# A change to a kernel

A Trainium2 kernel in raw Bass. Each change is traced through the code before it is run; then its result is given, and at the end why.

## The inputs

From the reference program:

~~~python
kernel_name = 'mk_sandwich_d1_jaxref_r8_1482c4'
_drawn_inputs = setup_inputs
def setup_inputs(seed: int=0):
    np.random.seed(seed)
    _w = jnp.asarray
    def _L0_attn_setup():
        import jax, jax.numpy as jnp
        import numpy as np
        B, N, E = (2, 256, 256)
        H, D = (16, 128)
        BASE = 10000.0
        def rope(t, offset=0):
            d = t.shape[-1]
            pos = jnp.arange(t.shape[1], dtype=jnp.float32) + offset
            inv = BASE ** (-jnp.arange(0, d, 2, dtype=jnp.float32) / d)
            ang = pos[:, None] * inv[None, :]
            cos = jnp.cos(ang)[None, :, None, :]
            sin = jnp.sin(ang)[None, :, None, :]
            t1, t2 = (t[..., :d // 2], t[..., d // 2:])
            return jnp.concatenate([t1 * cos - t2 * sin, t2 * cos + t1 * sin], axis=-1)
        key = jax.random.key(seed)
        ks = jax.random.split(key, 6)
        s = lambda k, shape, fan: jax.random.normal(k, shape, jnp.float32) / np.sqrt(fan)
        return {'x': jax.random.normal(ks[0], (B, N, E), jnp.float32), 'Wq': s(ks[1], (H * D, E), E), 'Wkv': s(ks[2], (2 * D, E), E), 'Wkvh': s(ks[3], (2 * H, E), E), 'Wg': s(ks[4], (2 * H, E), E), 'Wout': s(ks[5], (E, H * D), H * D)}
    _L0_attn_in = _L0_attn_setup()
    def _L0_ffn_setup():
        import jax, jax.numpy as jnp
        import numpy as np
        GROUP_SIZE = 64
        def ternary_quant(w_fp32, g=GROUP_SIZE):
            w = w_fp32.astype(jnp.bfloat16)
            w_g = w.reshape(-1, g)
            scale = jnp.clip(jnp.mean(jnp.abs(w_g), axis=-1, keepdims=True), 1e-08, None)
            q = jnp.clip(jnp.round(w_g / scale), -1, 1)
            w_hat = (q * scale).reshape(w.shape)
            return w + jax.lax.stop_gradient(w_hat - w)
        def rms_norm(x):
            eps = jnp.finfo(x.dtype).eps.astype(jnp.float32)
            xf = x.astype(jnp.float32)
            inv = jax.lax.rsqrt(jnp.mean(xf * xf, axis=-1, keepdims=True) + eps)
            return (xf * inv).astype(x.dtype)
        key = jax.random.key(seed)
        k1, k2, k3 = jax.random.split(key, 3)
        B, S, D = (2, 256, 256)
        H = 4 * D
        x = jax.random.normal(k1, (B, S, D), dtype=jnp.float32).astype(jnp.bfloat16)
        w_gate_up = jax.random.normal(k2, (2 * H, D), dtype=jnp.float32) * 0.02
        w_proj = jax.random.normal(k3, (D, H), dtype=jnp.float32) * 0.02
        return {'x': x, 'w_gate_up': w_gate_up, 'w_proj': w_proj}
    _L0_ffn_in = _L0_ffn_setup()
    _d = {'L0_attn_x': _L0_attn_in['x'], 'L0_attn_Wq': _L0_attn_in['Wq'], 'L0_attn_Wkv': _L0_attn_in['Wkv'], 'L0_attn_Wkvh': _L0_attn_in['Wkvh'], 'L0_attn_Wg': _L0_attn_in['Wg'], 'L0_attn_Wout': _L0_attn_in['Wout'], 'L0_ffn_w_gate_up': _L0_ffn_in['w_gate_up'], 'L0_ffn_w_proj': _L0_ffn_in['w_proj']}
    _x0 = _d['L0_attn_x']
    _d['L0_attn_x'] = jax.random.normal(jax.random.fold_in(jax.random.key(seed), 1), (16, 256, 256), dtype=_x0.dtype)
    del _x0
    return _d
def setup_inputs(seed=0):
    import zlib
    import numpy as np
    out = dict(_drawn_inputs(seed))
    spreads = {}
    factors = {}
    for name, (base, spread) in spreads.items():
        noise = np.random.default_rng([zlib.crc32(name.encode()), seed]).standard_normal(out[name].shape)
        drawn = base * np.exp(spread * noise) if base else spread * noise
        out[name] = jnp.asarray(drawn.astype(out[name].dtype))
    for name, factor in factors.items():
        out[name] = (out[name] * factor).astype(out[name].dtype)
    return out
~~~

## The kernel

This version passes the check below. Parts that the changes do not touch are left out, as marked.

~~~python
from contextlib import ExitStack
import numpy as np
import concourse.bass as bass
from concourse import mybir
F32 = mybir.dt.float32
F32R = mybir.dt.float32r
BF16 = mybir.dt.bfloat16
ACT = mybir.ActivationFunctionType
ALU = mybir.AluOpType
AX = mybir.AxisListType
P = 128
BATCH, N, E = 16, 256, 256
# ... lines 13 to 16 left out
RMS_EPS = float(np.finfo(np.float32).eps)
ROPE_BASE = 10000.0
NT = N // P
ET = E // P
TILES = BATCH * NT
HP = 2
PAIRS = H // HP
STEPS = BATCH * PAIRS
FT = FF // P
MASKED = -1e30
ARENA = 15360
# ... lines 28 to 36 stand in the diff
TAIL = dict(copy=5, stats=7, invert=9, norm_a=11, norm_b=12, add=14)
TAIL_LAST = dict(copy=5, stats=6, invert=6, norm_a=7, norm_b=7, add=7)
FLAG = dict(stats=0, norm=0, turn=1, up=2, sum=3, down=3, z=3, out=4)
FDRAIN = FLAG["out"]
FLEAD = 8
UNIT0 = dict(stats=-4, invert=-3, norm_a=-2, norm_b=-1, turn=0, split=0, split_lo=1, up=PAIRS + 1, multiply=PAIRS + 2)
FSTART = PAIRS + 1
FC = 2
WSTEP = dict(cast=5, sum=6, scale=7, above=9, below=10, decide=14, sign=16, change=17, finish=18, turn=23, copy=23,
             store_chunk=23, next_load=13)
CHUNKS = 6
ROUND = 2 * PAIRS
ROWS_STEP = 1
# ... lines 50 to 52 left out
def sandwich_kernel(nc, x, wq, wkv, wkvh, wg, wout, wgu, wproj, rope, out):
    ctx = ExitStack()
    with ctx:
        def sb(name, shape, dt=F32):
            return ctx.enter_context(nc.sbuf_tensor(name, shape, dt))
        def sem(name):
            return ctx.enter_context(nc.semaphore(name))
# ... lines 60 to 74 left out
        eps = sb("eps", [P, 1])
# ... lines 76 to 111 left out
        xn = carve(NT, E)
# ... lines 113 to 124 left out
        keys = [carve(N) for _ in range(2)][::-1]
# ... lines 126 to 164 left out
        ln1_agg = small[:, 60:64].rearrange("p (t a) -> p t a", a=2)
        ln1_rstd = small[:, 64:66]
        ln2_stat = small[:, 66:78].rearrange("p (t a) -> p t a", a=6)
        ln2_agg = small[:, 78:82].rearrange("p (t a) -> p t a", a=2)
        ln2_rstd = small[:, 82:84]
        gate_mark = small[:, 84:86]
        ln1_minus, ln2_minus = small[:, 90:92], small[:, 92:94]
        ln1_bias, ln2_bias = small[:, 86:88], small[:, 88:90]
# ... lines 173 to 181 left out
        minus_one = small3[:, 48:50]
        z_square = small3[:, 52:54]
        rows_dram = nc.dram_tensor("w_rows", [CHUNKS + 1, P, FF], F32, kind="Internal").ap()
# ... lines 185 to 188 left out
        Q_BANK, O_BANK, Y_BANK, F_BANK = bank[0], bank[5], bank[6], bank[7]
# ... lines 190 to 192 left out
        by_rows = lambda rows, t: rows.rearrange("p t e -> p (t e)").rearrange("p (b k t c) -> p t k b c", b=4, k=ET, t=NT)[:, t]
        by_blocks = lambda x_tile: x_tile.rearrange("p (k b c) -> p k b c", k=ET, b=4)
        moved_in = moved[:, :].rearrange("p (a g c) -> p g a c", a=4, c=P // 4)
        turned_out = F_BANK.rearrange("p (g q a) -> p g a q", a=4, q=P // 4)
        consts = sem("consts")
        zeroed = sem("zeroed")
        tables_in = sem("tables_in")
        x_first, x_second, x_half, x_rest = (sem(f"x_{k}") for k in ("first", "second", "half", "rest"))
        w_in = {k: sem(f"w_in_{k}") for k in ("q0", "q1", "kv", "hg", "o")}
        w_turned, w_hi_done, w_lo_done = sem("w_turned"), sem("w_hi_done"), sem("w_lo_done")
# ... lines 203 to 209 stand in the diff
            sem(k) for k in ("gate_exp", "gate_one", "decay_done", "coef_done", "kvw_done", "cum_done"))
        v_ready, v_hi_done, v_lo_done, vh_turned, vh_copied = (
            sem(k) for k in ("v_ready", "v_hi_done", "v_lo_done", "vh_turned", "vh_copied"))
        v_made, v_taken = sem("v_made"), sem("v_taken")
        kh_stored, kh_spread = sem("kh_stored"), sem("kh_spread")
        y_copied, ln2_stats, ln2_aggr, ln2_eps, ln2_inv, ln2_biased = (
            sem(k) for k in ("y_copied", "ln2_stats", "ln2_aggr", "ln2_eps", "ln2_inv", "ln2_biased"))
        ln2_done, x1_done = sem("ln2_done"), sem("x1_done")
        ln1_neg, ln2_neg = sem("ln1_neg"), sem("ln2_neg")
        last_lo_done = sem("last_lo_done")
        q_ready, q_swapped, q_cosined, q_sined, q_roped = (
            sem(k) for k in ("q_ready", "q_swapped", "q_cosined", "q_sined", "q_roped"))
        kh_in = [sem(f"kh_in{i}") for i in range(4)]
        k_scaled = sem("k_scaled")
        s_ready, s_max, p_exp, p_inv, p_ready = (
            sem(k) for k in ("s_ready", "s_max", "p_exp", "p_inv", "p_ready"))
        pt_ready, pt_hi_done, pt_lo_done, o_ready, o_hi_done, o_lo_done, y_added = (
            sem(k) for k in ("pt_ready", "pt_hi_done", "pt_lo_done", "o_ready", "o_hi_done", "o_lo_done", "y_added"))
        wt_rows, wt_in, wt_stored, wt_back = (sem(f"wt_{k}") for k in ("rows", "in", "stored", "back"))
        wt_cast, wt_summed, wt_scaled, wt_above, wt_compared, wt_decided, wt_signed, wt_changed, wt_done, wt_turned, wt_copied = (
            sem(f"wt_{k}") for k in ("cast", "summed", "scaled", "above", "compared", "decided", "signed", "changed", "done",
                                     "turned", "copied"))
        wgu_placed, wpr_placed = sem("wgu_placed"), sem("wpr_placed")
        x2_moved = sem("x2_moved")
        x2_stats, x2_aggr, x2_eps, x2_neg, x2_inv, x2_biased, x2_norm, x2_turned, x2_hi_done, x2_lo_done = (
            sem(f"x2_{k}") for k in ("stats", "aggr", "eps", "neg", "inv", "biased", "norm", "turned", "hi_done",
                                     "lo_done"))
        gate_ready, up_ready, gate_silu, h_ready, h_squared, ht_hi_done, ht_lo_done = (
            sem(k) for k in ("gate_ready", "up_ready", "gate_silu", "h_ready", "h_squared", "ht_hi_done", "ht_lo_done"))
        h_added, h_summed, sum_ready, z_squares, z_floored, z_ready = (
            sem(k) for k in ("h_added", "h_summed", "sum_ready", "z_squares", "z_floored", "z_ready"))
        z_stats, z_aggr, z_eps, z_neg, z_inv, z_biased, z_norm, res_done = (
            sem(k) for k in ("z_stats", "z_aggr", "z_eps", "z_neg", "z_inv", "z_biased", "z_norm", "res_done"))
        tile_done = sem("tile_done")
        stored = [sem(f"stored{i}") for i in range(2)]
        block = ctx.enter_context(nc.Block())
        def at_least(eng, s, value):
            if not (isinstance(value, int) and value <= 0):
                eng.wait_ge(s, value)
# ... lines 249 to 253 left out
        def front_at(g0, s, stage):
            if g0 == 0 and FIRST.get(stage) == s:
                return PAIRS
            if g0 + 2 * PAIRS < STEPS and AHEAD.get(stage) == s:
                return g0 + 2 * PAIRS
            if 0 < g0 and g0 + PAIRS < STEPS and FRONT.get(stage) == s:
                return g0 + PAIRS
        def tail_at(g0, s, stage):
            if g0 == STEPS and TAIL_LAST[stage] == s:
                return g0 - PAIRS
            back = TAIL[stage] // PAIRS
            if TAIL[stage] % PAIRS == s and g0 >= (back + 1) * PAIRS and (g0 < STEPS or back):
                return g0 - (back + 1) * PAIRS
# ... lines 267 to 272 left out
        def chunks_turned(c0):
            return min(CHUNKS, max(0, (c0 - PAIRS - ROUND) // ROUND))
        def chunks_done(c0, of=1):
# ... lines 276 to 335 left out
        def _(sp):
# ... lines 337 to 370 left out
            def spread_blocks(rows, landed):
                flat = rows.rearrange("p t e -> p (t e)")
                for b in range(4):
                    sp.dma_start(moved[b * 32:(b + 1) * 32, :].rearrange("q (a g) -> q a g", a=4),
                                 flat[:, b * P:(b + 1) * P]).then_inc(landed, 16)
            def batch(g0, par, steps):
                for s in range(steps):
# ... lines 378 to 380 left out
                        for c in range(CHUNKS):
                            sp.dma_start(w_final[c], tern_dram[c]).then_inc(wt_back, 16)
                    c0 = front_at(g0, s, "store")
                    if c0 is not None:
# ... lines 385 to 395 stand in the diff
                        at_least(sp, k_ready, c0)
                        sp.dma_start(k_swap[0:D // 2, :], k_turned[D // 2:D, :]).then_inc(k_swapped, 16)
                        sp.dma_start(k_swap[D // 2:D, :], k_turned[0:D // 2, :]).then_inc(k_swapped, 16)
                    if isinstance(g0, int) and g0 == 0 and s >= ROWS_STEP and s < ROWS_STEP + CHUNKS:
                        c = min(1 + s - ROWS_STEP, CHUNKS - 1)
                        o, i_ = rows_dram[1 + s - ROWS_STEP], pr_rows[c - (CHUNKS - ET)] if c >= CHUNKS - ET else gu_rows[c]
                        if c < CHUNKS - ET:
                            o = o.rearrange("p (t e) -> p t e", e=E)
                        sp.dma_start(o, i_).then_inc(wt_rows, 16)
# ... lines 405 to 409 left out
                    if c0 is not None:
                        rows = rows_flat[bass.ds(address(c0 * (P * FF // ROUND) + P * FF // 2), P * FF)]
# ... lines 412 to 414 left out
                    if c0 is not None:
                        rows = tern_flat[bass.ds(address(c0 * (P * FF // 2 // ROUND) - P * FF // 4), P * FF // 2)]
                        sp.wait_ge(wt_copied, chunks_done(c0) + ROUND)
# ... lines 418 to 443 left out
        def _(pool):
# ... lines 445 to 447 left out
            nc.gpsimd.memset(eps[:, :], LN_EPS).then_inc(zeroed, 1)
            nc.gpsimd.memset(mask[:, :], 0.0).then_inc(zeroed, 1)
            nc.gpsimd.memset(minus_one, -1.0).then_inc(zeroed, 1)
            pool.wait_ge(zeroed, 6)
            for m in (ident, ident_bf):
                nc.gpsimd.affine_select(out=m[:, :], in_=m[:, :], compare_op=ALU.not_equal, fill=1.0, base=0,
                                        pattern=[[-1, P]], channel_multiplier=1).then_inc(consts, 1)
            masked_fill = pool.to_reg(MASKED)
# ... lines 456 to 466 stand in the diff
                pool.wait_ge(ln1_neg, c0 + PAIRS)
                nc.gpsimd.tensor_tensor(ln1_bias, ln1_minus, ln1_rstd, ALU.mult).then_inc(ln1_biased, PAIRS)
            def key_rope(c0, par):
                pool.wait_ge(k_swapped, (c0 + PAIRS) * 32 // PAIRS)
                pool.wait_ge(k_cos_done, c0 + PAIRS)
# ... lines 472 to 481 stand in the diff
                pool.wait_ge(ln2_neg, c0 + PAIRS)
                nc.gpsimd.tensor_tensor(ln2_bias, ln2_minus, ln2_rstd, ALU.mult).then_inc(ln2_biased, PAIRS)
            def residual(c0):
                pool.wait_ge(ln2_done, c0 + 2 * PAIRS)
                xs = x_tiles(c0)
                nc.gpsimd.tensor_tensor(xs, xs, y_norm, ALU.add).then_inc(x1_done, PAIRS)
            def queries_sin(g0, s):
                at = pair_at(g0, s, LAG["rope"])
                if at:
                    g, p, _ = at
                    swap, spread = q_swap[p % 2], sinq.unsqueeze(1).to_broadcast([P, HP, N])
                    pool.wait_ge(q_swapped, g + 1)
                    nc.gpsimd.tensor_tensor(swap, swap, spread, ALU.mult).then_inc(q_sined, 1)
            def queries_add(g0, s):
                at = pair_at(g0, s, LAG["rope"])
                if at:
# ... lines 498 to 501 left out
                    nc.gpsimd.tensor_tensor(q_rot[p % 2], q_cos[p % 2], q_swap[p % 2], ALU.add).then_inc(q_roped, 1)
            def scale_keys(g0, par, s):
                at = pair_at(g0, s, LAG["key"])
                if at:
# ... lines 506 to 512 left out
                    nc.gpsimd.tensor_tensor(k_head[p % 2], keys[par].unsqueeze(1).to_broadcast([P, HP, N]), kh_all[p % 4],
                                            ALU.mult).then_inc(k_scaled, 1)
            def normalise(g0, s):
                at = pair_at(g0, s, LAG["softmax"])
                if at:
# ... lines 518 to 521 left out
                    nc.gpsimd.tensor_tensor(tb, tb, r.unsqueeze(3).to_broadcast([P, HP, 3, P]), ALU.mult).then_inc(p_ready, 1)
            def weights_scale(g0, s):
                c0 = chunk_at(g0, s, "scale")
                if c0 is not None:
                    pool.wait_ge(wt_summed, chunks_done(c0))
                    nc.gpsimd.tensor_scalar(w_scale, w_sums, 1.0 / GROUP, 1e-8, ALU.mult, ALU.max).then_inc(wt_scaled, ROUND)
                    nc.gpsimd.tensor_scalar(w_half, w_sums, 0.5 / GROUP, 0.5e-8, ALU.mult, ALU.max)\
                        .then_inc(wt_scaled, ROUND)
                    nc.gpsimd.tensor_scalar(w_below, w_sums, -0.5 / GROUP, -0.5e-8, ALU.mult, ALU.min)\
                        .then_inc(wt_scaled, ROUND)
# ... lines 532 to 536 left out
            def invert_x2(u):
# ... lines 538 to 541 left out
                nc.gpsimd.tensor_tensor(x2_minus, x2_agg[:, :, 0], minus_one, ALU.mult).then_inc(x2_neg, 1)
# ... lines 543 to 546 left out
                nc.gpsimd.tensor_tensor(x2_bias, x2_minus, x2_rstd, ALU.mult).then_inc(x2_biased, 1)
            def invert_z(u, i):
# ... lines 549 to 551 left out
                nc.gpsimd.tensor_tensor(z_rstd, z_agg[:, :, 1], z_floor[i], ALU.add).then_inc(z_eps, 1)
                nc.gpsimd.tensor_tensor(z_minus, z_agg[:, :, 0], minus_one, ALU.mult).then_inc(z_neg, 1)
# ... lines 554 to 557 left out
                nc.gpsimd.tensor_tensor(z_bias, z_minus, z_rstd, ALU.mult).then_inc(z_biased, 1)
# ... lines 559 to 636 left out
        def _(pe):
# ... lines 638 to 646 left out
            def turn_weight(i):
# ... lines 648 to 666 left out
                for o, i_ in blocks:
                    n = i_.shape[0]
                    last = nc.tensor.transpose(o, i_, ident[0:n, 0:n])
                last.then_inc(w_turned, 1)
            def turn_x(c0, par):
                at_least(pe, vh_copied, c0)
                if c0 == 0:
                    for t in range(NT):
                        pe.wait_ge(ln1_done, (t + 1) * (PAIRS // NT))
                        for k in range(ET):
                            last = nc.tensor.transpose(FIRST_BANK[:, k * N + t * P:k * N + (t + 1) * P],
                                                       xn[:, t, k * P:(k + 1) * P], ident[:, :])
# ... lines 679 to 684 stand in the diff
                                                   xn[:, t, k * P:(k + 1) * P], ident[:, :])
                last.then_inc(xt_turned, PAIRS)
            def project_keys(c0, par):
                pe.wait_ge(xt_lo_done, c0 + PAIRS)
                xs = [(xt_hi[par][:, k, :], xt_lo[par][:, k, :]) for k in range(ET)]
                three_passes(F_BANK[:, 0:N], [(wkv_hi[:, k, 0:D], wkv_lo[:, k, 0:D], *xs[k]) for k in range(ET)])
                three_passes(F_BANK[:, N:2 * N], [(whg_hi[:, k, :], whg_lo[:, k, :], *xs[k]) for k in range(ET)])\
# ... lines 692 to 729 left out
            def turn_vh(c0, par):
                pe.wait_ge(cum_done, c0 + PAIRS)
                pe.wait_ge(v_lo_done, c0 + PAIRS)
# ... lines 733 to 773 left out
            def turn(g0, par, s):
# ... lines 775 to 850 left out
            def turn_x2(u, i):
                pe.wait_ge(x2_norm, u * NT + NT)
                at_least(pe, x2_lo_done, u)
                if u == 0:
                    pe.wait_ge(vh_copied, STEPS)
# ... lines 856 to 903 left out
            def batch(g0, par, steps):
                for s in range(steps):
# ... lines 906 to 917 left out
                    c0 = front_at(g0, s, "vh_late")
                    if c0 is not None:
                        turn_vh(c0, 1 - par)
                    c0 = front_at(g0, s, "keys")
# ... lines 922 to 928 left out
                        for i in later_turns(g0, s):
                            turn_weight(i)
                    if is_first(g0, s):
                        pe.wait_ge(q_swapped, 1)
# ... lines 933 to 939 stand in the diff
                        project_values(c0, 1 - par)
                    c0 = front_at(g0, s, "made")
                    if c0 is not None:
                        make_values(c0, 1 - par)
                    c0 = front_at(g0, s, "turned")
                    if c0 is not None:
                        turn_values(c0, 1 - par)
                    if first_unit_at(g0, s, "turn"):
# ... lines 948 to 958 left out
            turn_x(0, 0)
# ... lines 960 to 964 left out
        def _(act):
            def weight_hi(i):
                what, hi, _, b, _ = turns[i]
# ... lines 968 to 981 stand in the diff
                for t in tiles:
                    nc.scalar.activation(y_norm[:, t, :], y_sb[:, t, :], ACT.Identity, bias=ln2_bias[:, t:t + 1],
                                         scale=ln2_rstd[:, t:t + 1]).then_inc(ln2_done, PAIRS // NT)
            def split_x(c0, par):
                act.wait_ge(xt_turned, c0 + PAIRS)
                at_least(act, q_ready, c0 - PAIRS)
                nc.scalar.activation(xt_hi[par][:, :, :].rearrange("p k n -> p (k n)"), F_BANK if c0 else FIRST_BANK, ACT.Copy)\
                    .then_inc(xt_hi_done, PAIRS)
            def swap_first_keys():
                act.wait_ge(k_sin_done, PAIRS)
                nc.scalar.activation(k_swap[0:D // 2, :], k_turned[D // 2:D, :], ACT.Copy).then_inc(k_swapped, 16)
                nc.scalar.activation(k_swap[D // 2:D, :], k_turned[0:D // 2, :], ACT.Copy).then_inc(k_swapped, 16)
            def gates(c0):
                act.wait_ge(kg_ready, c0 + PAIRS)
                nc.scalar.activation(F_BANK[2 * H:4 * H, N:2 * N], F_BANK[2 * H:4 * H, N:2 * N], ACT.Exp, scale=-1.0)\
                    .then_inc(gate_exp, PAIRS)
            def values_hi(c0, par):
                act.wait_ge(v_ready, c0 + PAIRS)
                at_least(act, o_ready, c0 - PAIRS)
                nc.scalar.activation(vals_hi[par][:, :, :].rearrange("p t d -> p (t d)"),
                                     (F_BANK if c0 else FIRST_BANK)[:, 0:N], ACT.Copy)\
                    .then_inc(v_hi_done, PAIRS)
            def take_values(c0):
                act.wait_ge(v_made, c0 - PAIRS)
                at_least(act, v_ready, c0)
                nc.scalar.activation(v_flat, F_BANK[:, 0:N], ACT.Copy).then_inc(v_taken, PAIRS)
            def copy_y(c0):
                act.wait_ge(y_added, c0 + PAIRS)
                act.wait_ge(ln2_done, c0 + PAIRS)
                nc.scalar.activation(y_sb.rearrange("p t e -> p (t e)"), Y_BANK, ACT.Copy).then_inc(y_copied, PAIRS)
            def swap(g0, s):
                at = pair_at(g0, s, LAG["swap"])
                if at:
# ... lines 1015 to 1020 left out
                    nc.scalar.activation(flat[half:D, :], Q_BANK[0:half, :], ACT.Copy).then_inc(q_swapped, 1)
            def exponent(g0, s):
                at = pair_at(g0, s, LAG["softmax"])
                if at:
# ... lines 1025 to 1027 left out
                    for j in range(HP):
                        act.wait_ge(s_max, head_count(g, j))
                        nc.scalar.activation(tb[:, j, 0:2 * P], tb[:, j, 0:2 * P], ACT.Exp, scale=-1.0,
                                             bias=nmax[p % 4][:, 2 * j:2 * j + 1], accum_out=rsum[p % 4][:, 2 * j:2 * j + 1])
                        nc.scalar.activation(tb[:, j, 2 * P:3 * P], tb[:, j, 2 * P:3 * P], ACT.Exp, scale=-1.0,
                                             bias=nmax[p % 4][:, 2 * j + 1:2 * j + 2],
                                             accum_out=rsum[p % 4][:, 2 * j + 1:2 * j + 2]).then_inc(p_exp, 1)
            def split_pt(g0, par, s):
                at = pair_at(g0, s, LAG["turn"])
                if at:
# ... lines 1038 to 1040 left out
                    if p == 0:
                        act.wait_ge(vh_copied, (g0 - PAIRS if back else g0) + PAIRS)
                    for j in range(HP):
# ... lines 1044 to 1046 left out
                        nc.scalar.activation(pt_hi[p % 2][:, HP * N + j * P:HP * N + (j + 1) * P], b[:, N:N + P], ACT.Copy,
                                             scale=vh[:, 1, h:h + 1]).then_inc(pt_hi_done, 1)
            def split_o(g0, s):
                at = pair_at(g0, s, LAG["value"])
                if at:
# ... lines 1052 to 1054 left out
                    nc.scalar.activation(o_hi[p % 2].rearrange("p h n -> p (h n)"), O_BANK, ACT.Copy).then_inc(o_hi_done, 1)
            def weights_cast(g0, s):
                c0 = chunk_at(g0, s, "cast")
                if c0 is not None:
                    act.wait_ge(wt_in, chunks_done(c0))
                    at_least(act, wt_done, chunks_done(c0) - ROUND)
                    nc.scalar.activation(w_bf, w_stage, ACT.Copy).then_inc(wt_cast, ROUND)
            def weights_copy(g0, s):
                c0 = chunk_at(g0, s, "copy")
                if c0 is not None:
                    act.wait_ge(wt_turned, chunks_done(c0))
                    nc.scalar.activation(w_turned_bf.bitcast(BF16), F_BANK.bitcast(BF16), ACT.Copy).then_inc(wt_copied, ROUND)
# ... lines 1067 to 1073 left out
            def high_hidden(u, i, c):
# ... lines 1075 to 1077 left out
                nc.scalar.activation(ht_hi[i][:, tiles, :], hid[i][:, tiles, :], ACT.Copy).then_inc(ht_hi_done, 1)
# ... lines 1079 to 1083 left out
            def norm_x2(u, i, tiles=range(NT)):
                act.wait_ge(x2_biased, u + 1)
                at_least(act, x2_turned, u - 1)
                if u == 0:
                    act.wait_ge(xt_turned, STEPS)
                for t in tiles:
                    o, i_ = x2_rows(u, i)[:, t, :], x_batch(u)[:, t, :]
                    if u > 0:
                        o, i_ = by_rows(x2_rows(u, i), t), by_blocks(i_)
                    nc.scalar.activation(o, i_, ACT.Identity, bias=x2_bias[:, t:t + 1],
                                         scale=x2_rstd[:, t:t + 1]).then_inc(x2_norm, 1)
            def norm_z(u, i):
                act.wait_ge(z_biased, u + 1)
                at_least(act, res_done, u - 1)
                for t in range(NT):
                    nc.scalar.activation(zn[i][:, t, :], Z_BANK[i][:, t * E:(t + 1) * E], ACT.Identity, bias=z_bias[:, t:t + 1],
                                         scale=z_rstd[:, t:t + 1]).then_inc(z_norm, 1)
# ... lines 1101 to 1107 left out
            def step(u0, s):
# ... lines 1109 to 1122 left out
                at = unit_at(u0, s, FLAG["turn"])
# ... lines 1124 to 1134 left out
                at = unit_at(u0, s, FLAG["up"])
                if at:
                    high_hidden(*at, 3)
                    square_hidden(*at, 3)
# ... lines 1139 to 1144 stand in the diff
                        gates(c0)
                    c0 = tail_at(g0, s, "copy")
                    if c0 is not None:
                        copy_y(c0)
                    c0 = front_at(g0, s, "values_hi")
# ... lines 1150 to 1156 left out
                    swap(g0, s)
                    if not is_first(g0, s) and not is_first(g0, s - 1):
                        for i in later_turns(g0, s):
                            weight_hi(i)
# ... lines 1161 to 1166 stand in the diff
                            norm_y(c0, (t,))
                        c0 = front_at(g0, s, stage)
                        if c0 is not None:
                            norm_x(c0, (t,))
                    c0 = front_at(g0, s, "taken")
# ... lines 1172 to 1174 left out
                    for t, stage in enumerate(("norm_a", "norm_b")):
                        if first_unit_at(g0, s, stage):
                            norm_x2(0, 0, (t,))
                    if first_unit_at(g0, s, "split"):
# ... lines 1179 to 1182 left out
                    if is_first(g0, s):
                        weight_hi(3)
                        values_hi(0, 0)
                    if is_first(g0, s) or is_first(g0, s - 1):
# ... lines 1187 to 1192 stand in the diff
            split_x(0, 0)
            weight_hi(2)
            gates(0)
            swap_first_keys()
# ... lines 1197 to 1199 left out
        def _(dve):
            nc.vector.memset(whg_hi[:, :, 4 * H:P].bitcast(F32), 0.0).then_inc(ln2_done, PAIRS)
            nc.vector.memset(whg_lo[:, :, 4 * H:P].bitcast(F32), 0.0).then_inc(x1_done, PAIRS)
            nc.vector.memset(small[:, 94:96], 0.0).then_inc(kh_in[0], 16)
            nc.vector.memset(ones[:, :], 1.0).then_inc(wt_copied, ROUND)
# ... lines 1205 to 1211 left out
            def stats_x(c0, tiles):
                xs = x_tiles(c0)
# ... lines 1214 to 1216 left out
                    dve.wait_ge(x_rest, 16)
                for t in tiles:
                    nc.vector.bn_stats(ln1_stat[:, t, :], xs[:, t, :]).then_inc(ln1_stats, PAIRS // NT)
            def gather_x(c0):
# ... lines 1221 to 1233 stand in the diff
                                        xt_hi[par][:, :, :].rearrange("p k n -> p (k n)").bitcast(F32), ALU.subtract)\
                    .then_inc(xt_lo_done, PAIRS)
            rows = slice(0, 2 * H)
            def keys_cos(c0):
                dve.wait_ge(gate_exp, c0 + PAIRS)
                at_least(dve, k_ready, c0)
                nc.vector.tensor_tensor(k_cos, F_BANK[:, 0:N], cosk, ALU.mult).then_inc(k_cos_done, PAIRS)
            def keys_sin(c0):
                dve.wait_ge(gate_exp, c0 + PAIRS)
                at_least(dve, k_swapped, c0 * 32 // PAIRS)
                nc.vector.tensor_tensor(k_turned, F_BANK[:, 0:N], sink, ALU.mult).then_inc(k_sin_done, PAIRS)
            def gates_one(c0):
                dve.wait_ge(gate_exp, c0 + PAIRS)
                at_least(dve, decay_done, c0)
                nc.vector.tensor_scalar(gate_e[rows, :], F_BANK[2 * H:4 * H, N:2 * N], 1.0, None, ALU.add)\
# ... lines 1249 to 1258 left out
            def coefs(c0):
                dve.wait_ge(decay_done, c0 + PAIRS)
                nc.vector.tensor_tensor_scan(coef[rows, :], ones[2 * H:4 * H, :].to_broadcast([2 * H, N]),
                                             decay_rows(c0), 1.0, ALU.mult, ALU.mult).then_inc(coef_done, PAIRS)
# ... lines 1263 to 1272 left out
            def values_lo(c0, par):
                dve.wait_ge(v_hi_done, c0 + PAIRS)
                nc.vector.tensor_tensor(vals_lo[par][:, :, :].rearrange("p t d -> p (t d)"), (F_BANK if c0 else FIRST_BANK)[:, 0:N],
                                        vals_hi[par][:, :, :].rearrange("p t d -> p (t d)").bitcast(F32), ALU.subtract)\
                    .then_inc(v_lo_done, PAIRS)
            def copy_vh(c0, par):
# ... lines 1279 to 1282 left out
                nc.vector.tensor_copy(vh_col[par][:, :, :].rearrange("p t h -> p (t h)"), F_BANK[:, first:first + NT * 2 * H])\
                    .then_inc(vh_copied, PAIRS)
# ... lines 1285 to 1288 left out
            def gather_y(c0):
                dve.wait_ge(ln2_stats, c0 + PAIRS)
                for t in range(NT):
                    nc.vector.bn_aggr(ln2_agg[:, t, :], ln2_stat[:, t, :]).then_inc(ln2_aggr, PAIRS // NT)
# ... lines 1293 to 1297 left out
            def queries_cos(g0, s):
                at = pair_at(g0, s, LAG["cos"])
                if at:
# ... lines 1301 to 1303 left out
                    nc.vector.tensor_tensor(q_cos[p % 2], heads(Q_BANK, N), cosq.unsqueeze(1).to_broadcast([P, HP, N]),
                                            ALU.mult).then_inc(q_cosined, 1)
# ... lines 1306 to 1426 left out
            def sum_floor(u, i):
                dve.wait_ge(sum_ready, u + 1)
                at_least(dve, z_eps, u - 1)
                nc.vector.tensor_reduce(z_square, heads(O_BANK[:, 0:NT * P], P), AX.X, ALU.add).then_inc(z_squares, 1)
# ... lines 1431 to 1447 left out
            def turn_x2(u):
                dve.wait_ge(x2_moved, u * 64)
                dve.wait_ge(x2_lo_done, u)
                nc.vector.transpose(turned_out, moved_in).then_inc(x2_turned, 1)
# ... lines 1452 to 1499 left out
            def batch(g0, par, steps):
                if isinstance(g0, int) and g0 == 0:
                    dve.wait_ge(x_second, 16)
                for s in range(steps):
                    weights_sum(g0, s)
                    weights_below(g0, s)
# ... lines 1506 to 1514 stand in the diff
                    if first_unit_at(g0, s, "split_lo"):
                        split_x2(0, 0)
                    c0 = front_at(g0, s, "key_cos")
# ... lines 1518 to 1520 left out
                    for half, stage in enumerate(("decay_a", "decay_b")):
                        c0 = front_at(g0, s, stage)
                        if c0 is not None:
                            decays(c0, half)
                    c0 = front_at(g0, s, "coef")
                    if c0 is not None:
                        coefs(c0)
                    c0 = tail_at(g0, s, "stats")
# ... lines 1529 to 1534 left out
                    c0 = front_at(g0, s, "gates_one")
                    if c0 is not None:
                        gates_one(c0)
                    for t, stage in enumerate(("stats_a", "stats_b")):
# ... lines 1539 to 1627 left out
~~~

## The check

Each version is built for the chip and then run in the instruction-level simulator with its race detector on. The run must end, and the outputs must be finite and agree with the reference within bounds. A version can fail by a data race, a semaphore race, a deadlock, NaN or inf, wrong values, a read of memory that it has not written, or a refusal by the build. The simulator fills memory that was never written with NaN and refuses most reads of bytes that still belong to an earlier tile.

## Change 1, to the kernel above

~~~diff
--- before.py
+++ after.py
@@ -28,9 +28,9 @@
 LAG = dict(project=0, cos=0, swap=0, key=0, rope=1, score=1, softmax=2, turn=3, value=4, out=5)
 DRAIN = LAG["out"] + 3
 VH_STEP = 1
-FRONT = dict(move=-1, turn=0, split=0, split_lo=1, keys=1, gates=2, gates_one=2, key_cos=3, key_swap=3, key_rope=4,
+FRONT = dict(turn=0, split=0, split_lo=1, keys=1, gates=2, gates_one=2, key_cos=3, key_swap=3, key_rope=4,
              decay_a=3, decay_b=4, coef=5, weigh=5, sum=5, store=6, made=5, taken=5, turned=6, values_hi=7, values_lo=7, vh=7)
-AHEAD = dict(stats_a=3, stats_b=4, invert=5, norm_a=6, norm_b=6, move=7)
+AHEAD = dict(stats_a=3, stats_b=4, invert=5, norm_a=6, norm_b=7)
 FIRST = dict(stats_a=0, stats_b=0, invert=0, norm_a=1, norm_b=1, turn=2, split=2, split_lo=3, keys=3, gates=4,
              gates_one=4, key_cos=5, key_swap=5, key_rope=6, decay_a=5, decay_b=6, coef=6, weigh=6, sum=6,
              store=6, values=6, values_hi=7, values_lo=7, vh_late=7)
@@ -203,7 +203,6 @@
         ln1_stats, ln1_aggr, ln1_eps, ln1_inv, ln1_biased, ln1_done = (
             sem(f"ln1_{k}") for k in ("stats", "aggr", "eps", "inv", "biased", "done"))
         xt_turned, xt_hi_done, xt_lo_done = sem("xt_turned"), sem("xt_hi_done"), sem("xt_lo_done")
-        x_moved = sem("x_moved")
         kg_ready, k_swapped, k_cos_done, k_sin_done, k_ready = (
             sem(k) for k in ("kg_ready", "k_swapped", "k_cos_done", "k_sin_done", "k_ready"))
         gate_exp, gate_one, decay_done, coef_done, kvw_done, cum_done = (
@@ -385,11 +384,6 @@
                         store_kh(c0, 1 - par)
                     if not is_first(g0, s) and not is_first(g0, s - 1):
                         spread_kh(g0, s + KH_LEAD)
-                    c0 = front_at(g0, s, "move")
-                    if c0 is not None:
-                        sp.wait_ge(ln1_done, c0 + PAIRS)
-                        at_least(sp, xt_turned, c0)
-                        spread_blocks(xn, x_moved)
                     c0 = front_at(g0, s, "key_swap")
                     if c0 is not None:
                         sp.wait_ge(k_sin_done, c0 + PAIRS)
@@ -456,11 +450,6 @@
             nc.gpsimd.affine_select(out=mask[:, P:2 * P], in_=mask[:, P:2 * P], compare_op=ALU.is_ge, fill=masked_fill, base=0,
                                     pattern=[[-1, P]], channel_multiplier=1).then_inc(consts, 1)
             def invert_x(c0):
-                pool.wait_ge(ln1_aggr, c0 + PAIRS)
-                at_least(pool, ln1_done, c0)
-                nc.gpsimd.tensor_tensor(ln1_rstd, ln1_agg[:, :, 1], eps[:, 0:1].to_broadcast([P, NT]), ALU.add)\
-                    .then_inc(ln1_eps, PAIRS)
-                nc.gpsimd.tensor_tensor(ln1_minus, ln1_agg[:, :, 0], minus_one, ALU.mult).then_inc(ln1_neg, PAIRS)
                 pool.wait_ge(ln1_eps, c0 + PAIRS)
                 nc.gpsimd.tensor_tensor(ln1_rstd, ln1_rstd, minus_half[:, 0:NT], ALU.pow).then_inc(ln1_inv, PAIRS)
                 pool.wait_ge(ln1_inv, c0 + PAIRS)
@@ -472,10 +461,6 @@
                 at_least(pool, k_scaled, c0 - PAIRS)
                 nc.gpsimd.tensor_tensor(keys[par], k_cos, k_swap, ALU.add).then_inc(k_ready, PAIRS)
             def invert_y(c0):
-                pool.wait_ge(ln2_aggr, c0 + PAIRS)
-                nc.gpsimd.tensor_tensor(ln2_rstd, ln2_agg[:, :, 1], eps[:, 0:1].to_broadcast([P, NT]), ALU.add)\
-                    .then_inc(ln2_eps, PAIRS)
-                nc.gpsimd.tensor_tensor(ln2_minus, ln2_agg[:, :, 0], minus_one, ALU.mult).then_inc(ln2_neg, PAIRS)
                 pool.wait_ge(ln2_eps, c0 + PAIRS)
                 nc.gpsimd.tensor_tensor(ln2_rstd, ln2_rstd, minus_half[:, 0:NT], ALU.pow).then_inc(ln2_inv, PAIRS)
                 pool.wait_ge(ln2_inv, c0 + PAIRS)
@@ -679,6 +664,8 @@
                     last.then_inc(xt_turned, PAIRS)
                     return
                 pe.wait_ge(ln1_done, c0 + PAIRS)
+                if chunks_turned(c0):
+                    pe.wait_ge(wt_copied, ROUND + ROUND * chunks_turned(c0))
                 for k in range(ET):
                     for t in range(NT):
                         last = nc.tensor.transpose(F_BANK[:, k * N + t * P:k * N + (t + 1) * P],
@@ -933,7 +920,7 @@
                         keep_busy(Q_BANK, 3)
                         spread_first()
                     c0 = front_at(g0, s, "turn")
-                    if c0 == PAIRS:
+                    if c0 is not None:
                         turn_x(c0, 1 - par)
                     c0 = front_at(g0, s, "values")
                     if c0 is not None:
@@ -968,14 +955,23 @@
                 o, view = turn_target(what, hi)
                 act.wait_ge(w_turned, i + 1)
                 nc.scalar.activation(o, view(bank[b]), ACT.Copy).then_inc(w_hi_done, 1)
+            def prepare_x(c0):
+                act.wait_ge(ln1_aggr, c0 + PAIRS)
+                at_least(act, ln1_done, c0)
+                nc.scalar.activation(ln1_rstd, ln1_agg[:, :, 1], ACT.Identity, bias=eps[:, 0:1]).then_inc(ln1_eps, PAIRS)
+                nc.scalar.activation(ln1_minus, ln1_agg[:, :, 0], ACT.Copy, scale=-1.0).then_inc(ln1_neg, PAIRS)
             def norm_x(c0, tiles):
                 xs = x_tiles(c0)
                 act.wait_ge(ln1_biased, c0 + PAIRS)
                 at_least(act, xt_turned, c0)
                 for t in tiles:
-                    o, i_ = (xn[:, t, :], xs[:, t, :]) if c0 < 2 * PAIRS else (by_rows(xn, t), by_blocks(xs[:, t, :]))
-                    nc.scalar.activation(o, i_, ACT.Identity, bias=ln1_bias[:, t:t + 1],
+                    nc.scalar.activation(xn[:, t, :], xs[:, t, :], ACT.Identity, bias=ln1_bias[:, t:t + 1],
                                          scale=ln1_rstd[:, t:t + 1]).then_inc(ln1_done, PAIRS // NT)
+            def prepare_y(c0):
+                act.wait_ge(ln2_aggr, c0 + PAIRS)
+                at_least(act, ln2_done, c0 + PAIRS)
+                nc.scalar.activation(ln2_rstd, ln2_agg[:, :, 1], ACT.Identity, bias=eps[:, 0:1]).then_inc(ln2_eps, PAIRS)
+                nc.scalar.activation(ln2_minus, ln2_agg[:, :, 0], ACT.Copy, scale=-1.0).then_inc(ln2_neg, PAIRS)
             def norm_y(c0, tiles):
                 act.wait_ge(ln2_biased, c0 + PAIRS)
                 act.wait_ge(x1_done, c0 + PAIRS)
@@ -1139,6 +1135,12 @@
             def batch(g0, par, steps):
                 for s in range(steps):
                     exponent(g0, s)
+                    c0 = front_at(g0, s, "invert")
+                    if c0 is not None and c0 > PAIRS:
+                        prepare_x(c0)
+                    c0 = tail_at(g0, s, "invert")
+                    if c0 is not None:
+                        prepare_y(c0)
                     first_silu(g0, s)
                     c0 = front_at(g0, s, "gates")
                     if c0 is not None:
@@ -1161,6 +1163,8 @@
                     c0 = front_at(g0, s, "split")
                     if c0 is not None:
                         split_x(c0, 1 - par)
+                    if front_at(g0, s, "invert") == PAIRS:
+                        prepare_x(PAIRS)
                     for t, stage in enumerate(("norm_a", "norm_b")):
                         c0 = tail_at(g0, s, stage)
                         if c0 is not None:
@@ -1187,6 +1191,7 @@
                         for i in later_turns(g0, s):
                             weight_hi(i)
                     weights_copy(g0, s)
+            prepare_x(0)
             weight_hi(0)
             norm_x(0, range(NT))
             weight_hi(1)
@@ -1221,13 +1226,6 @@
                 dve.wait_ge(ln1_stats, c0 + PAIRS)
                 for t in range(NT):
                     nc.vector.bn_aggr(ln1_agg[:, t, :], ln1_stat[:, t, :]).then_inc(ln1_aggr, PAIRS // NT)
-            def turn_x(c0):
-                dve.wait_ge(x_moved, (c0 // PAIRS - 1) * 64)
-                dve.wait_ge(vh_copied, c0)
-                dve.wait_ge(v_lo_done, c0)
-                if chunks_turned(c0):
-                    dve.wait_ge(wt_copied, ROUND + ROUND * chunks_turned(c0))
-                nc.vector.transpose(turned_out, moved_in).then_inc(xt_turned, PAIRS)
             def split_x(c0, par):
                 dve.wait_ge(xt_hi_done, c0 + PAIRS)
                 nc.vector.tensor_tensor(xt_lo[par][:, :, :].rearrange("p k n -> p (k n)"), F_BANK if c0 else FIRST_BANK,
@@ -1506,9 +1504,6 @@
                     weights_decide(g0, s)
                     weights_sign(g0, s)
                     weights_finish(g0, s)
-                    c0 = front_at(g0, s, "turn")
-                    if c0 is not None and c0 > PAIRS:
-                        turn_x(c0)
                     c0 = front_at(g0, s, "split_lo")
                     if c0 is not None:
                         split_x(c0, 1 - par)
~~~

### Trace

1. The diff, in order.
 - FRONT and AHEAD lose `move`, and AHEAD `norm_b` goes 6 to 7.
 - `x_moved` is dropped, with SP's `spread_blocks(xn, x_moved)`.
 - Pool's `invert_x` and `invert_y` lose the eps add and the negation.
 - PE's `turn_x` gains a wait on `wt_copied` and is called for every c0.
 - ACT gains `prepare_x` and `prepare_y`, writing `ln1_rstd`, `ln1_minus`, `ln2_rstd`, `ln2_minus`. `norm_x` writes `xn` in plain layout.
 - ACT calls these in `batch`, and `prepare_x(0)` first of all, before `weight_hi(0)`.
 - DVE loses `turn_x` and its call.

2. Stages. `PAIRS` is 8 and `STEPS` 128. In g0=0, "turn" fires at s=2 with c0=8. In g0=8 it fires at s=0 with c0=16, and in g0=112 with c0=120. At g0=0, AHEAD gives c0=16: norm_a at s=6, norm_b at s=7. Both precede s=0 of g0=8, where PE waits `ln1_done` >= 24. Each batch adds 2 x 4 = 8, so the count fits.

3. Layout. Does F_BANK hold what `split_x` expects? PE writes `F_BANK[:, k*N + t*P ...]` from `xn[:, t, k*P ...]`, 2 x 256 fp32 columns, exactly one bank. `norm_x` now writes `xn[:, t, :]` from `xs[:, t, :]`, the form already used at c0=8. The blocked views and the transpose of `moved` go together, so the values agree.

4. Is F_BANK free when PE writes it? The removed DVE code waited `vh_copied` c0, `v_lo_done` c0, and `wt_copied`. PE keeps `at_least(pe, vh_copied, c0)`. For c0=16, PE itself waited `v_lo_done` in `turn_vh` of the previous front, for the same total c0; later fronts go through `turn_values`, which has no such wait, and there the `vh_copied` wait likely covers DVE's read. The weight chunk wait is restored: c0=40 gives chunks_turned (40-24)//16 = 1, so `wt_copied` >= 32, where the opening DVE memset supplies the first 16. At c0=120 it gives 6, so 112. At c0=16 it gives 0 and no wait. The bank's readers are covered by these counts.

5. `xn` reuse. `norm_x(c0)` waits `xt_turned` >= c0. For c0=16 that is 16, met by PE's `turn_x(0)` and `turn_x(8)`. `xt_turned` is now incremented only by PE, 8 per batch up to 128, and `norm_x2` at u=0 waits for 128. The removed DMA read of `xn` needs no wait of its own any more. This closes.

6. Reuse of the small tiles. `prepare_x(c0)` overwrites `ln1_rstd` and `ln1_minus`. Earlier readers are Pool's bias product and ACT's `norm_x`. `at_least(act, ln1_done, c0)` covers both, because `norm_x` waited `ln1_biased`. Pool's pow follows `ln1_eps` and its product follows `ln1_inv` and `ln1_neg`. `ln1_agg` is rewritten by DVE's `gather_x`. Before the one for c0=24, at AHEAD steps of g0=8, DVE waited `xt_hi_done` >= 24 at s=1, which follows `ln1_done` and so both ACT reads for c0=16. This closes.

7. `prepare_y` waits `ln2_aggr` c0+8 and `ln2_done` c0+8. The DVE memset on `whg_hi` adds 8 to `ln2_done`, so c0=0 waits for 8 and c0=8 for 16, which is the preceding `norm_y`. That norm had waited `ln2_biased`. The tiles are free, and the +PAIRS is no miscount.

8. Could the new ACT waits deadlock? At AHEAD s=5 `prepare_x` stands after `exponent` and waits for DVE's aggregation, whose statistics are issued at steps 3 and 4. The aggregation call itself is left out. In g0=0 the c0=8 call is placed later, after `split_x`. For y, stats at 7 and invert at 9 leave room. The last tail has both at 6, after the copy at 5. PE's `turn_x` at s=0 needs only ACT and DVE work from the previous batch, and ACT's `split_x` waits behind it. No cycle appears in the printed lines.

9. Legality of the ACT operands. `ln1_agg[:, :, 1]` is a [P, 2] strided SBUF read in fp32. `bias=eps[:, 0:1]` is a [P, 1] pointer, and `scale=-1.0` is an immediate. Per the Trainium skill's "ScalarE: Activation LUTs", ACTIVATE computes func(scale * in + bias) with such operands, and cheap functions are in every table set. The arithmetic is equivalent.

10. Who orders the bytes of `eps` before ACT reads them? The writer is Pool: `nc.gpsimd.memset(eps[:, :], LN_EPS).then_inc(zeroed, 1)`. Before the change Pool was also the reader in `invert_x`, after its own `pool.wait_ge(zeroed, 6)`. Now the first reader is ACT's `prepare_x(0)`.

11. ACT's stream by hand. The block opens with function definitions only, and the call list begins `prepare_x(0)`, `weight_hi(0)`, with `weights_copy` inside `batch` just above. So the first ACT instructions are `act.wait_ge(ln1_aggr, 8)`, then `at_least(act, ln1_done, 0)`, which emits nothing, then the activation with bias `eps`. No wait on `zeroed` or `consts` precedes it.

12. Does `ln1_aggr` carry the Pool memset transitively? It comes from DVE's `bn_aggr`, behind `ln1_stats`, behind `bn_stats`, which waits on x loads (`x_rest` is visible among them). The printed DVE opening is memsets of its own. None of these depends on Pool's `zeroed`. Lines 1205 to 1211 and the waits for the first tiles are left out, but neither printed statistics function nor its inputs need anything from Pool. The wait that would carry it is ACT's `w_turned` in `weight_hi(0)`, through PE's transposes with `ident`, and it comes after the read. "Trainium Architecture" says the engines run in parallel and synchronise only through semaphores, so position in the file gives nothing.

13. Which failure shows? The memset is short and early while ACT waits for x from DRAM, so the value is probably there in time and NaN is unlikely. The pair is still an unordered Pool write and ACT read of the same SBUF bytes. The other new first reads, `ln1_agg` and `ln2_agg`, are ordered by their aggregation semaphores. Later `eps` reads come after `weight_hi(0)`, provided PE's ident wait exists, which the missing lines leave open.

14. Weighing. The transpose move, the counters and the WAR chains close. The possible ACT/DVE cycle in step 8 has no visible support. The removed `pool.wait_ge(zeroed, 6)` protection of `eps` has no replacement ahead of `prepare_x(0)`, and this is met at the first ACT instruction. The forecast is a data race on `eps`. The remaining chance of a pass lies in a left-out DVE wait on `zeroed`.

Verdict before the run: it fails with a data race (chance of passing: 20 in 100).

### Result

The version failed with a data race.

~~~text
RaceCondition: Single-core race (core 0)
READ(eps) without proper synchronization with prior op WRITE(eps) which is Pool instruction #8, but this READ is only synchronized with Pool instructions through #4.
Prior Instruction I-593 :  PL Memset out=[dt.float32@eps_set:[[1, 128], [1, 1]]] mode=Const constant=925353388  update:S[zeroed]++1
Current Instruction I-11904 : ACT Activation out=[dt.float32@arena_set+11328:[[15360, 128], [1, 2]]] in=[dt.float32@arena_set+11325:[[15360, 128], [2, 2]], dt.float32@eps_set:[[1, 128], [1, 1]], 1, 0] func=ActivationFunctionType.Identity  update:S[ln1_eps]+=8
~~~

## Trying a fix

Steps 10 to 12 found this fault. The message's READ is I-11904, the `prepare_x(0)` activation with bias `eps`; its WRITE is I-593, Pool instruction #8, while ACT is ordered only through Pool's #4. ACT needs its own wait for `zeroed` >= 6 before that first call, which also orders every later `eps` read.

~~~diff
--- before.py
+++ after.py
@@ -1192,4 +1192,5 @@
                             weight_hi(i)
                     weights_copy(g0, s)
+            act.wait_ge(zeroed, 6)
             prepare_x(0)
             weight_hi(0)
~~~

The wait uses the same count with which Pool guards its initial fills, so the `eps` memset is complete before ACT reads it, and ACT's program order carries that to `prepare_y`. Pool raises `zeroed` without needing ACT in the printed lines, so no new cycle is visible. The remaining risk is a left-out increment of `zeroed`, or a hidden wait cycle between ACT and DVE around the aggregation at step 5. A pass is likely. Chance of passing: 86 in 100.

The patched version deadlocked.

~~~text
DeadlockException: Deadlock detected!
simulate(): machine quiescent with 6 timeline(s) still parked — deadlock:
  Core 0: DVE waits for ACT, ACT waits for DVE.
  Core 0: DVE is stuck at I-15971 (TensorTensor, kernel.py:1216): w_hi_done (Sem113) is 3 and must be >= 4. ACT I-11931 (Activation, kernel.py:957) would add 1, but comes 3 instructions after I-11927, where ACT is stuck; 14 more instructions would add to it.
  Core 0: ACT is stuck at I-11927 (EventSemaphore, just before kernel.py:961): ln1_aggr (Sem116) is 8 and must be >= 16. DVE I-15979 (BNStatsAggregate, kernel.py:1229) would add 4, but comes 7 instructions after I-15971, where DVE is stuck; 29 more instructions would add to it.
[cut]
~~~

### A second try, on top of the first

The race on `eps` is gone and a deadlock that it hid now shows. ACT is stuck in `prepare_x` with `ln1_aggr` at 8 and 16 needed, so in `prepare_x(PAIRS)` of the first step. DVE's `gather_x` would add 4 at I-15979, but DVE is stuck earlier, at I-15971, with `w_hi_done` at 3 and 4 needed. That fourth increment is ACT's I-11931, three instructions behind its stuck wait: `weight_hi(3)`, called under `is_first(g0, s)` at the end of the step. The change put `if front_at(g0, s, "invert") == PAIRS:` before it and so closed the cycle. The preparation has to follow ACT's supplies to DVE, yet precede `norm_x` at step 1. The end of step 0 does both, and also clears `values_hi(0, 0)` and the later weight turns, which left-out DVE lines likely need too.

~~~diff
--- before.py
+++ after.py
@@ -1164,6 +1164,4 @@
                     if c0 is not None:
                         split_x(c0, 1 - par)
-                    if front_at(g0, s, "invert") == PAIRS:
-                        prepare_x(PAIRS)
                     for t, stage in enumerate(("norm_a", "norm_b")):
                         c0 = tail_at(g0, s, stage)
@@ -1192,4 +1190,6 @@
                             weight_hi(i)
                     weights_copy(g0, s)
+                    if front_at(g0, s, "invert") == PAIRS:
+                        prepare_x(PAIRS)
             act.wait_ge(zeroed, 6)
             prepare_x(0)
~~~

ACT now issues all its step 0 weight and value copies before it waits for `ln1_aggr` >= 16, so DVE can pass I-15971 and reach `gather_x`. `norm_x(8)` at step 1 still follows, and no count changes. Pool's `invert_x` now waits longer for `ln1_eps`; a cycle would need step 0 copies that depend on later Pool work. The early `prepare_x` at step 5 may hide a similar cycle in left-out lines. A pass remains more likely. Chance of passing: 76 in 100.

The patched version passed the check.

The run confirms that `eps` is now ordered and that the first-step cycle is broken, though nothing was run on a chip. The patch cures both faults and keeps the whole change. It gives up the early place of `prepare_x(PAIRS)`, so Pool's `invert_x` for that batch starts behind all of ACT's step 0. Placing it at the very end rested partly on a guess about left-out DVE lines. No place between `weight_hi(3)` and the end of the step was tried, so the need for the very end is not proven.

## Why change 1 failed

The rule for the race is in the skill page "Trainium Architecture": engines synchronise only through semaphores, and unsynced access to one memory is a real hazard. Before the change Pool both wrote and read `eps`, behind `pool.wait_ge(zeroed, 6)`. That line still stands, but it holds Pool and not ACT.

The deadlock has a rule of its own. Each engine runs its queue in order, so a wait holds back every increment issued after it. If the engine that would satisfy the wait first needs one of those increments, neither goes on. Before the change the wait for `ln1_aggr` stood in Pool's queue, where it held back none of ACT's copies.

A chip is exposed too. Whether the memset would in practice lose to the loads of x is not run.

The trace in hindsight. Steps 10 to 12 decided the first fault: new reader ACT, writer Pool, no `zeroed` in ACT's first wait.

Step 13 makes the order of the later `eps` reads hang on PE's `ident` wait, "which the missing lines leave open". The order does not need it: the printed `act.wait_ge(ln1_biased, c0 + PAIRS)` in `norm_x(0)` waits for 8 from Pool work issued after `pool.wait_ge(zeroed, 6)`.

Step 14 is loosely worded in "The removed `pool.wait_ge(zeroed, 6)` protection": the wait was kept, and the read left the queue it guards. The result settles step 12's doubt about unseen DVE waits, since order reaches Pool #4, short of #8.

Step 8 missed the second fault. It noted that the c0=8 call comes "later, after `split_x`", but did not ask which ACT increments of that step stand behind it. The printed lines show `weight_hi(3)` there, while DVE's wait for it is left out, so the cycle could be suspected but not proven. The pass of the patched version supports steps 2 to 7, whose lines it keeps.

To carry over. When an instruction moves to another engine, list every operand, constants set up at the start included, and find a wait on the new engine that reaches each writer before the first call. A wait left on the old engine's queue covers it only if the new engine first waits, directly or through another engine, for an increment issued behind that wait. Then list the increments that stand behind each moved wait in the new queue, and check that the awaited engine needs none of them first, directly or through another engine.
